# A change to a kernel

A Trainium2 kernel in raw Bass. Each change is traced through the code before it is run; then its result is given, and at the end why.

## The inputs

The reference program's inputs, by name, type and shape:

~~~text
x: float32 [64, 64, 512]
cond_1024: float32 [64, 256]
L0_cond_W3: float32 [256, 512]
L0_cond_b3: float32 [512]
L0_cond_W2: float32 [512, 512]
L0_cond_b2: float32 [512]
L0_ffn_W_base: float32 [512, 512]
L0_ffn_b_base: float32 [512]
L0_ffn_A_s: float32 [512, 16]
L0_ffn_B_s: float32 [16, 512]
L0_ffn_A_r: float32 [6, 512, 16]
L0_ffn_B_r: float32 [6, 16, 512]
L0_ffn_W_router: float32 [512, 6]
L0_ffn_b_router: float32 [6]
~~~

## The kernel

This version passes the check below. Parts that the changes do not touch are left out, as marked.

~~~python
import concourse.bass as bass
from concourse import mybir
from contextlib import ExitStack
def adaln_ffn(nc, x, cond, W3, b3, W2, b2, W_base, b_base, A_s, B_s, A_r, B_r, W_router, b_router, out):
    F32 = mybir.dt.float32
    F32R = mybir.dt.float32r
    ALU = mybir.AluOpType
    ACT = mybir.ActivationFunctionType
    AX = mybir.AxisListType
    P = 128
    B, N, D = x.shape
    Q = cond.shape[1]
    E, _, R = A_r.shape
    KC = D // P
    QC = Q // P
    TG = 512
    TT = TG // P
    BG = TG // N
    NG = B * N // TG
    S = 32
    NQ = P // S
    ONE = E
    SH = 16
    RO = 32
    WARM_LOAD, WARM_W3 = 9, 4
    assert ONE < SH and SH + R <= RO and RO + E * R == P and TT == KC and NG % 2 == 0 and NG >= 4
    x_groups = x.rearrange("b n d -> (b n) d").rearrange("(g t p) d -> g p t d", t=TT, p=P)
    x_quarters = x.rearrange("b n d -> (b n) d").rearrange("(g b i) (q f) -> g q i b f", b=TG // S, i=S, q=NQ)
    out_groups = out.rearrange("b n d -> (b n) d").rearrange("(g t p) d -> g p t d", t=TT, p=P)
    ctx = ExitStack()
    with ctx:
        def sb(name, shape, dt=F32):
            return ctx.enter_context(nc.sbuf_tensor(name, shape, dt))
        def bank(name):
            return ctx.enter_context(nc.psum_tensor(name, [P, 512], F32))
        def sem(name):
            return ctx.enter_context(nc.semaphore(name))
        edge = sb("edge", [P, 480])
        x_nat = [sb(f"x_nat{i}", [P, TT, D]) for i in range(2)]
        x_quart = [sb(f"x_quart{i}", [P, TG // S, KC * S]) for i in range(2)]
        xT = [sb(f"xT{i}", [P, TG]) for i in range(2)]
        out_nat = [sb(f"out_nat{i}", [P, TT, D]) for i in range(2)]
        x1_sum = sb("x1_sum", [P, KC, TG])
        x1_full = sb("x1_full", [P, KC, TG])
        x1_hi = [sb(f"x1_hi{i}", [P, KC, TG], F32R) for i in range(2)]
        x1_lo = [sb(f"x1_lo{i}", [P, KC, TG], F32R) for i in range(2)]
        y_hi = sb("y_hi", [P, KC, TG], F32R)
        y_lo = sb("y_lo", [P, KC, TG], F32R)
        h_sb = sb("h_sb", [P, TG])
        hw_full = sb("hw_full", [P, TG])
        hw_hi = sb("hw_hi", [P, TG], F32R)
        hw_lo = sb("hw_lo", [P, TG], F32R)
        W2_f = sb("W2_f", [P, KC, D])
        Wb_f = sb("Wb_f", [P, KC, D])
        Wd_f = sb("Wd_f", [P, KC, P])
        Wu_f = sb("Wu_f", [P, D])
        W2_hi = sb("W2_hi", [P, KC, D], F32R)
        W2_lo = sb("W2_lo", [P, KC, D], F32R)
        Wb_hi = sb("Wb_hi", [P, KC, D], F32R)
        Wb_lo = sb("Wb_lo", [P, KC, D], F32R)
# ... lines 61 to 68 left out
        vsum_head = sb("vsum_head", [P, KC, BG])
# ... lines 70 to 73 left out
        W3_sb = sb("W3_sb", [P, QC, D])
        cond_sb = sb("cond_sb", [B, Q])
        condT = sb("condT", [P, QC, B])
        qT = sb("qT", [P, KC, B])
        b3_sb = sb("b3_sb", [P, KC])
        b2_sb = sb("b2_sb", [P, KC])
        h_bias = sb("h_bias", [P, 1])
        ident = sb("ident", [P, P])
        earlier = sb("earlier", [P, E, E])
# ... lines 83 to 91 left out
        rden = sb("rden", [P, TT])
        w_full = sb("w_full", [P, TT, E])
        w_nat = sb("w_nat", [P, TT, S])
        w_pack = sb("w_pack", [P, TT, S], F32R)
        wT = sb("wT", [P, P])
        pick_one = sb("pick_one", [S, P])
        m2_ps = [bank(f"m2_ps{t}") for t in range(TT)]
        m1_ps = [bank(f"m1_ps{m}") for m in range(KC - 1)] + [m2_ps[2]]
        hT = bank("hT")
        q_ps = m1_ps
        head_ps = [m2_ps[0], m2_ps[1], m2_ps[3], hT]
        x_loaded = [sem(f"x_loaded{i}") for i in range(2)]
        head_loaded = [sem(f"head_loaded{t}") for t in range(TT)]
        head_turned = sem("head_turned")
        quart_loaded = [sem(f"quart_loaded{i}") for i in range(2)]
        stored = [sem(f"stored{i}") for i in range(2)]
        cond_loaded, W3_loaded, b3_loaded, b2_loaded = sem("cond_loaded"), sem("W3_loaded"), sem("b3_loaded"), sem("b2_loaded")
        W2_loaded = [sem(f"W2_loaded{c}") for c in range(KC)]
        Wb_loaded, Wd_loaded, Wu_loaded = sem("Wb_loaded"), sem("Wd_loaded"), sem("Wu_loaded")
        bias_loaded = sem("bias_loaded")
        idle_ready = sem("idle_ready")
        zeroed, ident_ready, const_ready = sem("zeroed"), sem("ident_ready"), sem("const_ready")
        bias_ready = sem("bias_ready")
        condT_done, condT_copied, q_done, qT_ready = sem("condT_done"), sem("condT_copied"), sem("q_done"), sem("qT_ready")
        W2_hi_ready, Wb_hi_ready, Wd_hi_ready, Wu_hi_ready = sem("W2_hi_ready"), sem("Wb_hi_ready"), sem("Wd_hi_ready"), sem("Wu_hi_ready")
        W2_lo_ready, Wb_lo_ready, Wd_lo_ready, Wu_lo_ready = sem("W2_lo_ready"), sem("Wb_lo_ready"), sem("Wd_lo_ready"), sem("Wu_lo_ready")
        vsum_head_ready = sem("vsum_head_ready")
        xT_ready, vsum_ready, x1_sum_ready, x1_full_ready = sem("xT_ready"), sem("vsum_ready"), sem("x1_sum_ready"), sem("x1_full_ready")
        x1_hi_ready, x1_lo_ready = sem("x1_hi_ready"), sem("x1_lo_ready")
        m1_done, y_full_ready, y_hi_ready, y_lo_ready = sem("m1_done"), sem("y_full_ready"), sem("y_hi_ready"), sem("y_lo_ready")
        h_done, h_ready = sem("h_done"), sem("h_ready")
# ... lines 123 to 128 left out
        GATE_STEPS = 9
        UP_TILES = (2, 0, 1, 3)
        block = ctx.enter_context(nc.Block())
        def per_batch(ap):
            return ap.rearrange("p (b n) -> p b n", n=N)
        def nth(g, par, unit):
            return (g + par) * (unit // 2)
        def turned(g, c):
            return KC * (g - 1) + c + 1
        def steps(eng, step):
            for g in range(3):
                step(g, g % 2)
            with eng.Fori(0, (NG - 4) // 2) as pair:
                for half in range(2):
                    step(pair * 2 + (3 + half), (3 + half) % 2)
            step(NG - 1, (NG - 1) % 2)
        def place(g):
            return tuple(isinstance(g, int) and g == n for n in (0, 1, NG - 1))
        def load_A_r(eng, chunks):
            for k in chunks:
                eng.dma_start(Wd_f[:, k, RO:P].rearrange("p (e r) -> p e r", r=R),
                              A_r[:, k * P:(k + 1) * P, :].rearrange("e p r -> p e r")).then_inc(Wd_loaded, 16)
        @block.sync
        def _(sp):
            def at(groups, g):
                if isinstance(g, int):
                    return groups[g]
                view = groups[bass.ds(g, 1)]
                return view.rearrange("a p t d -> (a p) t d") if len(view.shape) == 4 else \
                    view.rearrange("a q p t d -> (a q) p t d")
            def load_quarters(g, par):
                quarters = at(x_quarters, g)
                for q in range(NQ):
                    sp.dma_start(x_quart[par][q * S:(q + 1) * S, :, :], quarters[q]).then_inc(quart_loaded[par], 16)
            for t in range(TT):
                sp.dma_start(x_nat[0][:, t, :], x_groups[0][:, t, :]).then_inc(head_loaded[t], 16)
            sp.dma_start(W3_sb[:, :, :], W3.rearrange("(k p) d -> p k d", p=P)).then_inc(W3_loaded, 16)
            for c in range(KC):
                sp.dma_start(W2_f[:, c, :], W2.rearrange("(p c) n -> p c n", c=KC)[:, c, :]).then_inc(W2_loaded[c], 16)
            sp.dma_start(Wb_f[:, :, :], W_base.rearrange("(k p) d -> p k d", p=P)).then_inc(Wb_loaded, 16)
            sp.wait_ge(zeroed, 3)
            sp.dma_start(Wd_f[:, :, 0:E], W_router.rearrange("(k p) e -> p k e", p=P)).then_inc(Wd_loaded, 16)
            sp.dma_start(Wd_f[:, :, SH:SH + R], A_s.rearrange("(k p) r -> p k r", p=P)).then_inc(Wd_loaded, 16)
            load_A_r(sp, range(KC // 2, KC))
            load_quarters(1, 1)
            sp.dma_start(b2_sb[:, :], b2.rearrange("(k p) -> p k", p=P), allow_slow_non_contiguous=True).then_inc(b2_loaded, 16)
            sp.wait_ge(zeroed, 4)
            sp.dma_start(Wu_f[ONE:ONE + 1, :], b_base.rearrange("(a d) -> a d", a=1)).then_inc(Wu_loaded, 16)
            sp.dma_start(Wu_f[SH:SH + R, :], B_s).then_inc(Wu_loaded, 16)
            sp.dma_start(Wu_f[RO:P, :], B_r.rearrange("e r d -> (e r) d")).then_inc(Wu_loaded, 16)
            def store(g, par, added=(2, 3, 3, 4)):
                for t in range(TT):
                    sp.wait_ge(out_ready, TT * g + added[t])
                    sp.dma_start(at(out_groups, g)[:, t, :], out_nat[par][:, t, :]).then_inc(stored[par], 16)
            def step(g, par, first=False):
                if not (isinstance(g, int) and g + 2 >= NG):
                    if not first:
                        sp.wait_ge(xT_ready, turned(g, KC - 1))
                    load_quarters(g + 2, par)
                if not first:
                    store(g - 1, 1 - par)
                if not (isinstance(g, int) and g + 1 >= NG):
                    sp.dma_start(x_nat[1 - par][:, :, :], at(x_groups, g + 1)).then_inc(x_loaded[1 - par], 16)
                    sp.wait_ge(wT_ready, g + 1)
                    for q in range(NQ):
                        spread = wT[q * S:q * S + E, :].unsqueeze(1).to_broadcast([E, R, P])
                        sp.dma_start(gatesT[RO:P, q * P:(q + 1) * P], spread).then_inc(gates_spread, 16)
            step(0, 0, first=True)
            with sp.Fori(0, (NG - 4) // 2) as pair:
                for half in range(2):
                    step(pair * 2 + (1 + half), (1 + half) % 2)
            for g in range(NG - 3, NG):
                step(g, g % 2)
            store(NG - 1, (NG - 1) % 2, (1, 2, 3, 4))
            for par in range(2):
                sp.wait_ge(stored[par], 16 * TT * (NG // 2))
        @block.gpsimd
        def _(pool):
            nc.gpsimd.memset(ident[:, :], 0.0).then_inc(zeroed, 1)
            nc.gpsimd.memset(earlier[:, :, :], 1.0).then_inc(zeroed, 1)
            nc.gpsimd.memset(Wd_f[:, :, :], 0.0).then_inc(zeroed, 1)
            nc.gpsimd.memset(Wu_f[:, :], 0.0).then_inc(zeroed, 1)
            pool.wait_ge(zeroed, 2)
            nc.gpsimd.affine_select(out=ident[:, :], in_=ident[:, :], compare_op=ALU.not_equal, fill=1.0,
                                    base=0, pattern=[[-1, P]], channel_multiplier=1).then_inc(ident_ready, 1)
            nc.gpsimd.affine_select(out=earlier[:, :, :], in_=earlier[:, :, :], compare_op=ALU.is_gt, fill=0.0,
                                    base=0, pattern=[[1, E], [-1, E]], channel_multiplier=0).then_inc(const_ready, 1)
            nc.gpsimd.memset(w_pack[:, :, :].bitcast(F32), 0.0).then_inc(pick_step, 1)
            nc.gpsimd.memset(pick_one[:, :], 0.0).then_inc(pick_step, 1)
            nc.gpsimd.memset(w_nat[:, :, :], 0.0).then_inc(const_ready, 1)
            nc.gpsimd.memset(gatesT[0:RO, :], 1.0).then_inc(const_ready, 1)
            nc.gpsimd.memset(w_quads[:, :].bitcast(F32), 0.0).then_inc(const_ready, 1)
            pool.wait_ge(pick_step, 2)
            nc.gpsimd.memset(w_pack[:, :, 2 * E:2 * E + 1].bitcast(F32), 1.0).then_inc(const_ready, 1)
            experts = pick_one[:, RO:P].rearrange("p (e r) -> p e r", r=R)
            nc.gpsimd.affine_select(out=experts, in_=experts, compare_op=ALU.not_equal, fill=1.0,
                                    base=0, pattern=[[-1, E], [0, R]], channel_multiplier=1).then_inc(pick_step, 1)
            nc.gpsimd.affine_select(out=pick_one[:, 0:RO], in_=pick_one[:, 0:RO], compare_op=ALU.not_equal, fill=1.0,
                                    base=-2 * E, pattern=[[0, RO]], channel_multiplier=1).then_inc(pick_step, 1)
            pool.wait_ge(pick_step, 4)
            nc.gpsimd.affine_select(out=experts, in_=experts, compare_op=ALU.not_equal, fill=1.0,
                                    base=-E, pattern=[[-1, E], [0, R]], channel_multiplier=1).then_inc(pick_step, 1)
            def scale(g, c):
                n = KC * g + c
                pool.wait_ge(x1_sum_ready, n + 1)
                pool.wait_ge(x1_lo_ready, n + 1 - KC)
                nc.gpsimd.tensor_tensor(per_batch(x1_full[:, c, :]), per_batch(x1_sum[:, c, :]),
                                        qT[:, c, bass.ds(BG * g, BG)].unsqueeze(2).to_broadcast([P, BG, N]),
                                        ALU.mult).then_inc(x1_full_ready, 1)
            def W_rest(lo, full, hi, ready):
                nc.gpsimd.tensor_tensor(lo, full, hi.bitcast(F32), ALU.subtract).then_inc(ready, 1)
            for c in range(KC):
                pool.wait_ge(W2_hi_ready, c + 1)
                W_rest(W2_lo[:, c, :], W2_f[:, c, :], W2_hi[:, c, :], W2_lo_ready)
            pool.wait_ge(Wd_hi_ready, 1)
            W_rest(Wd_lo[:, :, :], Wd_f[:, :, :], Wd_hi[:, :, :], Wd_lo_ready)
            for k in range(KC):
                pool.wait_ge(Wb_hi_ready, k + 1)
                W_rest(Wb_lo[:, k, :], Wb_f[:, k, :], Wb_hi[:, k, :], Wb_lo_ready)
            scale(1, 0)
            scale(1, 1)
            pool.wait_ge(Wu_hi_ready, 1)
            W_rest(Wu_lo[:, :], Wu_f[:, :], Wu_hi[:, :], Wu_lo_ready)
            for c in range(2, KC):
                scale(1, c)
            with pool.Fori(2, NG) as g:
                for c in range(KC):
                    scale(g, c)
        @block.scalar
        def _(act):
            act.dma_start(cond_sb[:, :], cond).then_inc(cond_loaded, 16)
            act.dma_start(b3_sb[:, :], b3.rearrange("(p c) -> p c", c=KC)).then_inc(b3_loaded, 16)
            act.wait_ge(ident_ready, 1)
            nc.scalar.activation(h_bias[:, :], ident[:, ONE:ONE + 1], ACT.Copy).then_inc(bias_ready, 1)
            act.wait_ge(bias_ready, 1)
            act.dma_start(h_bias[0:E, :], b_router.rearrange("(e a) -> e a", a=1)).then_inc(bias_loaded, 16)
            def x1_split(g, par, c):
                act.wait_ge(x1_full_ready, KC * g + c + 1)
                nc.scalar.activation(x1_hi[par][:, c, :], x1_full[:, c, :], ACT.Copy).then_inc(x1_hi_ready, 1)
            def relu(g, m, first):
                n = KC * g + m
                act.wait_ge(m1_done, n + 1)
                nc.scalar.activation(y_hi[:, m, :], m1_ps[m][:, :], ACT.Relu,
                                     bias=b2_sb[:, m:m + 1]).then_inc(y_hi_ready, 1)
                nc.scalar.activation(m1_ps[m][:, :], m1_ps[m][:, :], ACT.Relu,
                                     bias=b2_sb[:, m:m + 1]).then_inc(y_full_ready, 1)
            act.wait_ge(condT_done, 1)
            nc.scalar.activation(condT[:, :, :], m1_ps[0][:, 0:QC * B].rearrange("p (k b) -> p k b", b=B), ACT.Copy).then_inc(condT_copied, 1)
            act.wait_ge(zeroed, 3)
            load_A_r(act, range(KC // 2))
            act.wait_ge(b3_loaded, 16)
            def q_relu(c):
                act.wait_ge(q_done, c + 1)
                nc.scalar.activation(qT[:, c, :], q_ps[c][:, 0:B], ACT.Relu,
                                     bias=b3_sb[:, c:c + 1]).then_inc(qT_ready, 1)
            def W2_split(c):
                act.wait_ge(W2_loaded[c], 16)
                nc.scalar.activation(W2_hi[:, c, :], W2_f[:, c, :], ACT.Copy).then_inc(W2_hi_ready, 1)
            def x1_split_head(c):
                act.wait_ge(x1_full_ready, c + 1)
                nc.scalar.activation(x1_hi[0][:, c, :], head_ps[c][:, :], ACT.Copy).then_inc(x1_hi_ready, 1)
            q_relu(0)
            W2_split(0)
            q_relu(1)
            x1_split_head(0)
            q_relu(2)
            x1_split_head(1)
            q_relu(3)
            W2_split(1)
            W2_split(2)
            x1_split_head(2)
            W2_split(3)
            act.wait_ge(Wd_loaded, 16 * (2 + KC))
            nc.scalar.activation(Wd_hi[:, :, :], Wd_f[:, :, :], ACT.Copy).then_inc(Wd_hi_ready, 1)
            x1_split_head(3)
            act.wait_ge(Wb_loaded, 16)
            for k in range(KC):
                nc.scalar.activation(Wb_hi[:, k, :], Wb_f[:, k, :], ACT.Copy).then_inc(Wb_hi_ready, 1)
            act.wait_ge(b2_loaded, 16)
            act.wait_ge(bias_loaded, 16)
            def pick_round():
                act.wait_ge(pick_step, 5)
                for q in range(NQ):
                    nc.scalar.activation(pick[q * S:(q + 1) * S, :], pick_one[:, :], ACT.Copy).then_inc(pick_ready, 1)
            def w_spread(g):
                act.wait_ge(wT_ready, NG)
                for q in range(NQ):
                    nc.scalar.activation(w_quads[q * S:(q + 1) * S, q * P:(q + 1) * P], wT[q * S:(q + 1) * S, :],
                                         ACT.Copy).then_inc(w_quads_ready, 1)
            def hw_split(toks, n):
                act.wait_ge(hw_ready, n)
                nc.scalar.activation(hw_hi[:, toks], hw_full[:, toks], ACT.Copy).then_inc(hw_hi_ready, 1)
            act.wait_ge(const_ready, 5)
            def step(g, par):
                first, second, last = place(g)
                def split(c):
                    if not last:
                        x1_split(g + 1, 1 - par, c)
                for m in range(KC):
                    relu(g, m, first)
                    if m == 0 and not first:
                        hw_split(slice(0, TG), g)
                    if not first and m >= (2 if second else 1):
                        split(m - (2 if second else 1))
                if first:
                    act.wait_ge(Wu_loaded, 48)
                    nc.scalar.activation(Wu_hi[:, :], Wu_f[:, :], ACT.Copy).then_inc(Wu_hi_ready, 1)
                    pick_round()
                act.wait_ge(h_done, g + 1)
                if not first:
                    act.wait_ge(logit_ready, g)
                for q in range(NQ):
                    nc.scalar.activation(h_head[q * S:(q + 1) * S, :], hT[0:S, q * P:(q + 1) * P], ACT.Identity,
                                         bias=h_bias[0:S, 0:1]).then_inc(h_head_ready, 1)
                if last:
                    nc.scalar.activation(h_sb[:, :], hT[:, :], ACT.Identity, bias=h_bias[:, 0:1]).then_inc(h_ready, 1)
                if first:
                    split(0)
                    split(1)
                if second:
                    split(2)
                act.wait_ge(logit_ready, g + 1)
                nc.scalar.activation(expo[:, :, :], logit[:, :, :], ACT.Exp).then_inc(expo_ready, 1)
                if first:
                    split(2)
                if last:
                    w_spread(g)
                split(3)
                if last:
                    hw_split(slice(0, TG // 2), g + 1)
                    hw_split(slice(TG // 2, TG), g + 2)
            steps(act, step)
        @block.vector
        def _(dve):
            nc.vector.memset(idle[:, :], 0.0).then_inc(idle_ready, 1)
            def turn_x(g, par, c):
                if c == 0:
                    dve.wait_ge(quart_loaded[par], nth(g, par, 16 * NQ))
                nc.vector.transpose(xT[c % 2][:, :], x_quart[par][:, :, :].rearrange("p b (i c) -> p c b i", c=KC)[:, c]).then_inc(xT_ready, 1)
            def sum_x(g, c):
                dve.wait_ge(xT_ready, turned(g, c))
                nc.vector.tensor_reduce(vsum[c % 2][:, :], per_batch(xT[c % 2][:, :]), AX.X,
                                        ALU.add).then_inc(vsum_ready, 1)
            def add_sum(g, c):
                dve.wait_ge(vsum_ready, turned(g, c))
                dve.wait_ge(x1_full_ready, KC * g + c + 1 - KC)
                nc.vector.scalar_tensor_tensor(
                    out=per_batch(x1_sum[:, c, :]), in0=per_batch(xT[c % 2][:, :]), scalar=float(N),
                    in1=vsum[c % 2][:, :].unsqueeze(2).to_broadcast([P, BG, N]),
                    op0=ALU.mult, op1=ALU.add).then_inc(x1_sum_ready, 1)
            def x1_rest(g, par, c):
                dve.wait_ge(x1_hi_ready, KC * g + c + 1)
                nc.vector.tensor_tensor(x1_lo[par][:, c, :], x1_full[:, c, :],
                                        x1_hi[par][:, c, :].bitcast(F32), ALU.subtract).then_inc(x1_lo_ready, 1)
            def y_rest(g, m):
                dve.wait_ge(y_full_ready, KC * g + m + 1)
                nc.vector.tensor_tensor(y_lo[:, m, :], m1_ps[m][:, :],
                                        y_hi[:, m, :].bitcast(F32), ALU.subtract).then_inc(y_lo_ready, 1)
            def sum_head(c):
                dve.wait_ge(head_turned, c + 1)
                nc.vector.tensor_reduce(vsum_head[:, c, :], per_batch(head_ps[c][:, :]), AX.X,
                                        ALU.add).then_inc(vsum_head_ready, 1)
                dve.wait_ge(vsum_head_ready, c + 1)
                nc.vector.scalar_tensor_tensor(
                    out=per_batch(head_ps[c][:, :]), in0=per_batch(head_ps[c][:, :]), scalar=float(N),
                    in1=vsum_head[:, c, :].unsqueeze(2).to_broadcast([P, BG, N]),
                    op0=ALU.mult, op1=ALU.add).then_inc(x1_sum_ready, 1)
            def scale_head(c):
                dve.wait_ge(qT_ready, c + 1)
                dve.wait_ge(x1_sum_ready, c + 1)
                nc.vector.tensor_tensor(per_batch(head_ps[c][:, :]), per_batch(head_ps[c][:, :]),
                                        qT[:, c, 0:BG].unsqueeze(2).to_broadcast([P, BG, N]),
                                        ALU.mult).then_inc(x1_full_ready, 1)
            def rest_head(c):
                dve.wait_ge(x1_hi_ready, c + 1)
                nc.vector.tensor_tensor(x1_lo[0][:, c, :], head_ps[c][:, :],
                                        x1_hi[0][:, c, :].bitcast(F32), ALU.subtract).then_inc(x1_lo_ready, 1)
            sum_head(0)
            sum_head(1)
            scale_head(0)
            scale_head(1)
            rest_head(0)
            sum_head(2)
            scale_head(2)
            rest_head(1)
            sum_head(3)
            scale_head(3)
            rest_head(2)
            rest_head(3)
            dve.wait_ge(const_ready, 5)
            def rank_experts(g):
                done = GATE_STEPS * g
                dve.wait_ge(h_head_ready, NQ * (g + 1))
                nc.vector.transpose(h_nat[:, :, :], h_head[:, :].rearrange("p (b i) -> p b i", i=S)).then_inc(gate_step, 1)
                dve.wait_ge(gate_step, done + 1)
                nc.vector.tensor_reduce(lmax[:, :], gate_logits, AX.X, ALU.max).then_inc(gate_step, 1)
                dve.wait_ge(gate_step, done + 2)
                nc.vector.tensor_tensor(logit[:, :, :], gate_logits,
                                        lmax[:, :].unsqueeze(2).to_broadcast([P, TT, E]),
                                        ALU.subtract).then_inc(logit_ready, 1)
                dve.wait_ge(logit_ready, g + 1)
                nc.vector.tensor_tensor(diff[:, :, :, :],
                                        logit[:, :, :].unsqueeze(2).to_broadcast([P, TT, E, E]),
                                        logit[:, :, :].unsqueeze(3).to_broadcast([P, TT, E, E]),
                                        ALU.subtract).then_inc(gate_step, 1)
                dve.wait_ge(gate_step, done + 3)
                flat = "p t e j -> p t (e j)"
                nc.vector.scalar_tensor_tensor(
                    out=tie[:, :, :, :].rearrange(flat), in0=diff[:, :, :, :].rearrange(flat), scalar=0.0,
                    in1=earlier[:, :, :].rearrange("p e j -> p (e j)").unsqueeze(1).to_broadcast([P, TT, E * E]),
                    op0=ALU.is_ge, op1=ALU.mult).then_inc(gate_step, 1)
                dve.wait_ge(gate_step, done + 4)
                nc.vector.scalar_tensor_tensor(
                    out=beats[:, :, :, :].rearrange(flat), in0=diff[:, :, :, :].rearrange(flat), scalar=0.0,
                    in1=tie[:, :, :, :].rearrange(flat), op0=ALU.is_gt, op1=ALU.max).then_inc(gate_step, 1)
                dve.wait_ge(gate_step, done + 5)
                nc.vector.tensor_reduce(rank[:, :, :], beats[:, :, :, :], AX.X, ALU.add).then_inc(gate_step, 1)
            def gates(g, last):
                done = GATE_STEPS * g
                dve.wait_ge(expo_ready, g + 1)
                nc.vector.tensor_reduce(den[:, :], expo[:, :, :], AX.X, ALU.add).then_inc(gate_step, 1)
                dve.wait_ge(gate_step, done + 7)
                nc.vector.scalar_tensor_tensor(out=expo_top[:, :, :], in0=rank[:, :, :], scalar=1.5,
# ... lines 452 to 467 left out
            def weigh(g):
                if not (isinstance(g, int) and g == 0):
                    dve.wait_ge(hw_hi_ready, g)
                dve.wait_ge(gates_spread, 16 * NQ * (g + 1))
                nc.vector.scalar_tensor_tensor(out=hw_full[:, :], in0=hT[:, :], scalar=h_bias[:, 0:1],
                                               in1=gatesT[:, :], op0=ALU.add, op1=ALU.mult).then_inc(hw_ready, 1)
            def weigh_last(toks):
                dve.wait_ge(hw_hi_ready, NG - 1)
                dve.wait_ge(h_ready, 1)
                dve.wait_ge(gates_done, 1)
                nc.vector.tensor_tensor(hw_full[:, toks], hT[:, toks], h_sb[:, toks], ALU.mult).then_inc(hw_ready, 1)
            def hw_rest(toks, n):
                dve.wait_ge(hw_hi_ready, n)
                nc.vector.tensor_tensor(hw_lo[:, toks], hw_full[:, toks], hw_hi[:, toks].bitcast(F32),
                                        ALU.subtract).then_inc(hw_lo_ready, 1)
# ... lines 483 to 496 left out
                def turn(*chunks):
                    for c in () if last else chunks:
                        turn_x(g + 1, 1 - par, c)
                def total(*chunks):
                    for c in () if last else chunks:
                        sum_x(g + 1, c)
                        add_sum(g + 1, c)
                def rest(*chunks):
                    for c in () if last else chunks:
                        x1_rest(g + 1, 1 - par, c)
                def weigh_before():
                    weigh(g - 1)
                def hw_rest_before():
                    hw_rest(slice(0, TG), g)
# ... lines 511 to 578 left out
        def _(pe):
            def keep_warm(n):
                for _ in range(n):
                    nc.tensor.matmul(m2_ps[2][:, :], idle[:, 0:P], idle[:, :], start=True, stop=True)
            pe.wait_ge(idle_ready, 1)
            keep_warm(WARM_LOAD)
            pe.wait_ge(ident_ready, 1)
            pe.wait_ge(cond_loaded, 16)
            for k in range(QC):
                last = nc.tensor.transpose(m1_ps[0][:, k * B:(k + 1) * B], cond_sb[:, k * P:(k + 1) * P], ident[0:B, 0:B])
            last.then_inc(condT_done, 1)
            for t in range(TT):
                pe.wait_ge(head_loaded[t], 16)
                for c in range(KC):
                    turn = nc.tensor.transpose(head_ps[c][:, t * P:(t + 1) * P],
                                               x_nat[0][:, t, :].rearrange("p (f c) -> p c f", c=KC)[:, c], ident[:, :])
                    if t == TT - 1:
                        turn.then_inc(head_turned, 1)
            keep_warm(WARM_W3)
            def product(psum, terms, start, stop):
                for i, (lhsT, rhs) in enumerate(terms):
                    mm = nc.tensor.matmul(psum, lhsT, rhs, start=start and i == 0,
                                          stop=stop and i == len(terms) - 1)
                return mm
            def m1(g, par, m):
# ... lines 604 to 606 left out
                for k in range(KC):
                    if m == 0:
                        pe.wait_ge(x1_lo_ready, KC * g + k + 1)
                    mm = product(m1_ps[m][:, :], [(W2_hi[:, k, cols], x1_hi[par][:, k, :]),
                                                 (W2_hi[:, k, cols], x1_lo[par][:, k, :]),
                                                 (W2_lo[:, k, cols], x1_hi[par][:, k, :])], k == 0, k == KC - 1)
                mm.then_inc(m1_done, 1)
            def q(c):
                for k in range(QC):
                    mm = nc.tensor.matmul(q_ps[c][:, 0:B], W3_sb[:, k, :].rearrange("p (f c) -> p c f", c=KC)[:, c],
                                          condT[:, k, :], start=(k == 0), stop=(k == QC - 1))
                mm.then_inc(q_done, 1)
            def m1_first():
                def chunk(m, k, W, x1):
                    return nc.tensor.matmul(m1_ps[m][:, :], W[:, k, m * P:(m + 1) * P], x1[0][:, k, :],
                                            start=k == 0 and W is W2_hi and x1 is x1_hi,
                                            stop=k == KC - 1 and x1 is x1_lo)
                for k in range(KC // 2):
                    pe.wait_ge(x1_hi_ready, k + 1)
                    pe.wait_ge(W2_hi_ready, k + 1)
                    for m in range(KC):
                        if k == 0:
                            pe.wait_ge(qT_ready, m + 1)
                        chunk(m, k, W2_hi, x1_hi)
                    pe.wait_ge(W2_lo_ready, k + 1)
                    for m in range(KC):
                        chunk(m, k, W2_lo, x1_hi)
                    pe.wait_ge(x1_lo_ready, k + 1)
                    for m in range(KC):
                        chunk(m, k, W2_hi, x1_lo)
                for tiles in ((0, 1), (2, 3)):
                    for k in range(KC // 2, KC):
                        pe.wait_ge(x1_hi_ready, k + 1)
                        pe.wait_ge(W2_lo_ready, k + 1)
                        for m in tiles:
                            chunk(m, k, W2_hi, x1_hi)
                            chunk(m, k, W2_lo, x1_hi)
                            pe.wait_ge(x1_lo_ready, k + 1)
                            last = chunk(m, k, W2_hi, x1_lo)
                            if k == KC - 1:
                                last.then_inc(m1_done, 1)
            def h(g, k, first):
                if k == 0 and first:
                    pe.wait_ge(Wd_lo_ready, 1)
                elif k == 0:
                    pe.wait_ge(hw_ready, g)
                pe.wait_ge(y_hi_ready, KC * g + k + 1)
                product(hT[:, :], [(Wd_hi[:, k, :], y_hi[:, k, :]),
                                   (Wd_lo[:, k, :], y_hi[:, k, :])], k == 0, False)
                pe.wait_ge(y_lo_ready, KC * g + k + 1)
                mm = product(hT[:, :], [(Wd_hi[:, k, :], y_lo[:, k, :])], False, k == KC - 1)
                if k == KC - 1:
                    mm.then_inc(h_done, 1)
            def m2(t, k, first):
                toks = slice(t * P, (t + 1) * P)
                if first and t == 0:
                    pe.wait_ge(Wb_lo_ready, k + 1)
                product(m2_ps[t][:, :], [(y_hi[:, k, toks], Wb_hi[:, k, :]),
                                        (y_hi[:, k, toks], Wb_lo[:, k, :]),
                                        (y_lo[:, k, toks], Wb_hi[:, k, :])], k == 0, False)
            def up(tiles, n):
                for i, t in enumerate(tiles):
                    toks = slice(t * P, (t + 1) * P)
                    if i == 0:
                        pe.wait_ge(hw_hi_ready, n)
                    product(m2_ps[t][:, :], [(hw_hi[:, toks], Wu_hi[:, :]),
                                            (hw_hi[:, toks], Wu_lo[:, :])], False, False)
                    if i == 0:
                        pe.wait_ge(hw_lo_ready, n)
                    product(m2_ps[t][:, :], [(hw_lo[:, toks], Wu_hi[:, :])], False, True).then_inc(m2_done, 1)
            def expand():
                pe.wait_ge(pick_ready, NQ)
                pe.wait_ge(h_ready, 1)
                pe.wait_ge(w_quads_ready, NQ)
                nc.tensor.matmul(hT[:, :], pick[:, :], w_quads[:, :], start=True, stop=True).then_inc(gates_done, 1)
            pe.wait_ge(W3_loaded, 16)
            pe.wait_ge(condT_copied, 1)
            for c in range(KC):
                q(c)
            def step(g, par):
                first, second, last = place(g)
                if first:
                    m1_first()
                else:
                    for m in range(KC - 1):
                        m1(g, par, m)
                    up(UP_TILES, g)
                    m1(g, par, KC - 1)
                for k in range(KC - 1):
                    h(g, k, first)
                    if first:
                        m2(0, k, first)
                if not first:
                    pe.wait_ge(out_ready, TT * (g - 1) + 2)
                    m2(0, 0, first)
                    m2(0, 1, first)
                h(g, KC - 1, first)
                if not first:
                    m2(0, 2, first)
                m2(0, 3, first)
                if not first:
                    pe.wait_ge(out_ready, TT * g)
                others = [(t, k) for t in range(1, TT) for k in range(KC)]
                if not last:
                    for t, k in others:
                        m2(t, k, first)
                    if first:
                        pe.wait_ge(Wu_lo_ready, 1)
                else:
                    for t, k in others[:-3]:
                        m2(t, k, first)
                    expand()
                    for t, k in others[-3:]:
                        m2(t, k, first)
                    up(range(TT // 2), g + 1)
                    up(range(TT // 2, TT), g + 2)
            steps(pe, step)
_INS = ['x', 'cond_1024', 'L0_cond_W3', 'L0_cond_b3', 'L0_cond_W2', 'L0_cond_b2', 'L0_ffn_W_base', 'L0_ffn_b_base',
        'L0_ffn_A_s', 'L0_ffn_B_s', 'L0_ffn_A_r', 'L0_ffn_B_r', 'L0_ffn_W_router', 'L0_ffn_b_router']
_OUTS = [((64, 64, 512), 'float32')]
def kernel(**inputs):
# ... lines 728 to 733 left out
    for name in _INS:
        a = _np.ascontiguousarray(inputs[name])
        arrays[f"in_{name}_dram"] = a
        args.append(nc.dram_tensor(f"in_{name}_dram", a.shape, _mybir.dt.from_np(a.dtype), kind="ExternalInput").ap())
    for i, (shape, dtype) in enumerate(_OUTS):
        dt = _mybir.dt.from_np(_np.dtype(dtype))
        args.append(nc.dram_tensor(f"out_{i}_dram", shape, dt, kind="ExternalOutput").ap())
# ... lines 741 to 744 left out
~~~

## The check

Each version is built for the chip and then run in the instruction-level simulator with its race detector on. The run must end, and the outputs must be finite and agree with the reference within bounds. A version can fail by a data race, a semaphore race, a deadlock, NaN or inf, wrong values, a read of memory that it has not written, or a refusal by the build. The simulator fills memory that was never written with NaN and refuses most reads of bytes that still belong to an earlier tile. The race detector takes semaphore waits and drains, with what follows from them, as order. Queue order serves between TensorE's matmuls and transposes, except in the row-tile case below; on another engine it does not order a compute instruction's write after an earlier compute instruction's read, whatever the distance. It also counts as data races, when nothing orders them, two engines on one PSUM bank and 32-partition quadrant, reads included; two matmuls from different row tiles of one tiling mode into one bank and quadrant; and two Pool instructions in which different Q7 cores both read or both write the same 16 partitions, the cores being counted from each operand's start partition. A wait on an engine's compute instruction covers its earlier compute instructions. Most reads of SBUF or PSUM bytes last written under another tensor's name are refused, padding included.

## Change 1, to the kernel above

~~~diff
--- before.py
+++ after.py
@@ -22,7 +22,7 @@
     ONE = E
     SH = 16
     RO = 32
-    WARM_LOAD, WARM_W3 = 9, 4
+    WARM_LOAD, WARM_COND, WARM_SUM = 7, 1, 4
     assert ONE < SH and SH + R <= RO and RO + E * R == P and TT == KC and NG % 2 == 0 and NG >= 4
     x_groups = x.rearrange("b n d -> (b n) d").rearrange("(g t p) d -> g p t d", t=TT, p=P)
     x_quarters = x.rearrange("b n d -> (b n) d").rearrange("(g b i) (q f) -> g q i b f", b=TG // S, i=S, q=NQ)
@@ -43,6 +43,7 @@
         x1_sum = sb("x1_sum", [P, KC, TG])
         x1_full = sb("x1_full", [P, KC, TG])
         x1_hi = [sb(f"x1_hi{i}", [P, KC, TG], F32R) for i in range(2)]
+        q_nat = x1_full[0:B, 0, :].rearrange("b (c f) -> b c f", c=KC)
         x1_lo = [sb(f"x1_lo{i}", [P, KC, TG], F32R) for i in range(2)]
         y_hi = sb("y_hi", [P, KC, TG], F32R)
         y_lo = sb("y_lo", [P, KC, TG], F32R)
@@ -95,17 +96,20 @@
         w_pack = sb("w_pack", [P, TT, S], F32R)
         wT = sb("wT", [P, P])
         pick_one = sb("pick_one", [S, P])
-        m2_ps = [bank(f"m2_ps{t}") for t in range(TT)]
+        head_ps = ctx.enter_context(nc.psum_tensor("head_ps", [P, 2, 2, 2, TG // 2], F32))
+        m2_ps = [head_ps[:, 0, 0].rearrange("p a n -> p (a n)"), head_ps[:, 0, 1].rearrange("p a n -> p (a n)"), bank("m2_ps2"),
+                 head_ps[:, 1, 0].rearrange("p a n -> p (a n)")]
         m1_ps = [bank(f"m1_ps{m}") for m in range(KC - 1)] + [m2_ps[2]]
-        hT = bank("hT")
-        q_ps = m1_ps
-        head_ps = [m2_ps[0], m2_ps[1], m2_ps[3], hT]
+        hT = head_ps[:, 1, 1].rearrange("p a n -> p (a n)")
+        q_ps, qT_ps = m1_ps[1], m1_ps[2]
+        def head_x(c):
+            return head_ps[:, c % 2, :, c // 2, :]
         x_loaded = [sem(f"x_loaded{i}") for i in range(2)]
         head_loaded = [sem(f"head_loaded{t}") for t in range(TT)]
         head_turned = sem("head_turned")
         quart_loaded = [sem(f"quart_loaded{i}") for i in range(2)]
         stored = [sem(f"stored{i}") for i in range(2)]
-        cond_loaded, W3_loaded, b3_loaded, b2_loaded = sem("cond_loaded"), sem("W3_loaded"), sem("b3_loaded"), sem("b2_loaded")
+        cond_loaded, W3_loaded, b3_loaded, b2_loaded = sem("cond_loaded"), [sem(f"W3_loaded{k}") for k in range(QC)], sem("b3_loaded"), sem("b2_loaded")
         W2_loaded = [sem(f"W2_loaded{c}") for c in range(KC)]
         Wb_loaded, Wd_loaded, Wu_loaded = sem("Wb_loaded"), sem("Wd_loaded"), sem("Wu_loaded")
         bias_loaded = sem("bias_loaded")
@@ -113,6 +117,7 @@
         zeroed, ident_ready, const_ready = sem("zeroed"), sem("ident_ready"), sem("const_ready")
         bias_ready = sem("bias_ready")
         condT_done, condT_copied, q_done, qT_ready = sem("condT_done"), sem("condT_copied"), sem("q_done"), sem("qT_ready")
+        q_copied, q_turned, half_sum_ready = sem("q_copied"), sem("q_turned"), sem("half_sum_ready")
         W2_hi_ready, Wb_hi_ready, Wd_hi_ready, Wu_hi_ready = sem("W2_hi_ready"), sem("Wb_hi_ready"), sem("Wd_hi_ready"), sem("Wu_hi_ready")
         W2_lo_ready, Wb_lo_ready, Wd_lo_ready, Wu_lo_ready = sem("W2_lo_ready"), sem("Wb_lo_ready"), sem("Wd_lo_ready"), sem("Wu_lo_ready")
         vsum_head_ready = sem("vsum_head_ready")
@@ -160,18 +165,18 @@
                 quarters = at(x_quarters, g)
                 for q in range(NQ):
                     sp.dma_start(x_quart[par][q * S:(q + 1) * S, :, :], quarters[q]).then_inc(quart_loaded[par], 16)
+            for k in range(QC):
+                sp.dma_start(W3_sb[:, k, :], W3[k * P:(k + 1) * P, :]).then_inc(W3_loaded[k], 16)
             for t in range(TT):
                 sp.dma_start(x_nat[0][:, t, :], x_groups[0][:, t, :]).then_inc(head_loaded[t], 16)
-            sp.dma_start(W3_sb[:, :, :], W3.rearrange("(k p) d -> p k d", p=P)).then_inc(W3_loaded, 16)
             for c in range(KC):
                 sp.dma_start(W2_f[:, c, :], W2.rearrange("(p c) n -> p c n", c=KC)[:, c, :]).then_inc(W2_loaded[c], 16)
             sp.dma_start(Wb_f[:, :, :], W_base.rearrange("(k p) d -> p k d", p=P)).then_inc(Wb_loaded, 16)
             sp.wait_ge(zeroed, 3)
             sp.dma_start(Wd_f[:, :, 0:E], W_router.rearrange("(k p) e -> p k e", p=P)).then_inc(Wd_loaded, 16)
             sp.dma_start(Wd_f[:, :, SH:SH + R], A_s.rearrange("(k p) r -> p k r", p=P)).then_inc(Wd_loaded, 16)
-            load_A_r(sp, range(KC // 2, KC))
+            load_A_r(sp, range(KC))
             load_quarters(1, 1)
-            sp.dma_start(b2_sb[:, :], b2.rearrange("(k p) -> p k", p=P), allow_slow_non_contiguous=True).then_inc(b2_loaded, 16)
             sp.wait_ge(zeroed, 4)
             sp.dma_start(Wu_f[ONE:ONE + 1, :], b_base.rearrange("(a d) -> a d", a=1)).then_inc(Wu_loaded, 16)
             sp.dma_start(Wu_f[SH:SH + R, :], B_s).then_inc(Wu_loaded, 16)
@@ -240,11 +245,15 @@
             for c in range(KC):
                 pool.wait_ge(W2_hi_ready, c + 1)
                 W_rest(W2_lo[:, c, :], W2_f[:, c, :], W2_hi[:, c, :], W2_lo_ready)
+            def Wb_rest(k):
+                pool.wait_ge(Wb_hi_ready, k + 1)
+                W_rest(Wb_lo[:, k, :], Wb_f[:, k, :], Wb_hi[:, k, :], Wb_lo_ready)
+            Wb_rest(0)
+            Wb_rest(1)
             pool.wait_ge(Wd_hi_ready, 1)
             W_rest(Wd_lo[:, :, :], Wd_f[:, :, :], Wd_hi[:, :, :], Wd_lo_ready)
-            for k in range(KC):
-                pool.wait_ge(Wb_hi_ready, k + 1)
-                W_rest(Wb_lo[:, k, :], Wb_f[:, k, :], Wb_hi[:, k, :], Wb_lo_ready)
+            Wb_rest(2)
+            Wb_rest(3)
             scale(1, 0)
             scale(1, 1)
             pool.wait_ge(Wu_hi_ready, 1)
@@ -258,6 +267,7 @@
         def _(act):
             act.dma_start(cond_sb[:, :], cond).then_inc(cond_loaded, 16)
             act.dma_start(b3_sb[:, :], b3.rearrange("(p c) -> p c", c=KC)).then_inc(b3_loaded, 16)
+            act.dma_start(b2_sb[:, :], b2.rearrange("(k p) -> p k", p=P), allow_slow_non_contiguous=True).then_inc(b2_loaded, 16)
             act.wait_ge(ident_ready, 1)
             nc.scalar.activation(h_bias[:, :], ident[:, ONE:ONE + 1], ACT.Copy).then_inc(bias_ready, 1)
             act.wait_ge(bias_ready, 1)
@@ -274,36 +284,35 @@
                                      bias=b2_sb[:, m:m + 1]).then_inc(y_full_ready, 1)
             act.wait_ge(condT_done, 1)
             nc.scalar.activation(condT[:, :, :], m1_ps[0][:, 0:QC * B].rearrange("p (k b) -> p k b", b=B), ACT.Copy).then_inc(condT_copied, 1)
-            act.wait_ge(zeroed, 3)
-            load_A_r(act, range(KC // 2))
             act.wait_ge(b3_loaded, 16)
             def q_relu(c):
-                act.wait_ge(q_done, c + 1)
-                nc.scalar.activation(qT[:, c, :], q_ps[c][:, 0:B], ACT.Relu,
+                act.wait_ge(q_turned, c + 1)
+                nc.scalar.activation(qT[:, c, :], qT_ps[:, c * B:(c + 1) * B], ACT.Relu,
                                      bias=b3_sb[:, c:c + 1]).then_inc(qT_ready, 1)
             def W2_split(c):
                 act.wait_ge(W2_loaded[c], 16)
                 nc.scalar.activation(W2_hi[:, c, :], W2_f[:, c, :], ACT.Copy).then_inc(W2_hi_ready, 1)
             def x1_split_head(c):
                 act.wait_ge(x1_full_ready, c + 1)
-                nc.scalar.activation(x1_hi[0][:, c, :], head_ps[c][:, :], ACT.Copy).then_inc(x1_hi_ready, 1)
-            q_relu(0)
+                nc.scalar.activation(x1_hi[0][:, c, :].rearrange("p (h n) -> p h n", h=2), head_x(c), ACT.Copy).then_inc(x1_hi_ready, 1)
+            def Wb_split(k):
+                nc.scalar.activation(Wb_hi[:, k, :], Wb_f[:, k, :], ACT.Copy).then_inc(Wb_hi_ready, 1)
+            for c in range(KC):
+                q_relu(c)
             W2_split(0)
-            q_relu(1)
             x1_split_head(0)
-            q_relu(2)
+            for c in range(1, KC):
+                W2_split(c)
             x1_split_head(1)
-            q_relu(3)
-            W2_split(1)
-            W2_split(2)
+            act.wait_ge(Wb_loaded, 16)
+            Wb_split(0)
+            Wb_split(1)
             x1_split_head(2)
-            W2_split(3)
+            Wb_split(2)
+            Wb_split(3)
             act.wait_ge(Wd_loaded, 16 * (2 + KC))
             nc.scalar.activation(Wd_hi[:, :, :], Wd_f[:, :, :], ACT.Copy).then_inc(Wd_hi_ready, 1)
             x1_split_head(3)
-            act.wait_ge(Wb_loaded, 16)
-            for k in range(KC):
-                nc.scalar.activation(Wb_hi[:, k, :], Wb_f[:, k, :], ACT.Copy).then_inc(Wb_hi_ready, 1)
             act.wait_ge(b2_loaded, 16)
             act.wait_ge(bias_loaded, 16)
             def pick_round():
@@ -384,37 +393,43 @@
                 dve.wait_ge(y_full_ready, KC * g + m + 1)
                 nc.vector.tensor_tensor(y_lo[:, m, :], m1_ps[m][:, :],
                                         y_hi[:, m, :].bitcast(F32), ALU.subtract).then_inc(y_lo_ready, 1)
-            def sum_head(c):
-                dve.wait_ge(head_turned, c + 1)
-                nc.vector.tensor_reduce(vsum_head[:, c, :], per_batch(head_ps[c][:, :]), AX.X,
+            def q_copy(chunks):
+                dve.wait_ge(q_done, 1)
+                nc.vector.tensor_copy(q_nat[:, chunks, :],
+                                      q_ps[0:B, :].rearrange("b (f c) -> b c f", c=KC)[:, chunks]).then_inc(q_copied, 1)
+            def sum_head(c, half, n):
+                x_half, some = head_x(c)[:, half], slice(half * (BG // 2), (half + 1) * (BG // 2))
+                dve.wait_ge(head_turned, KC * half + (c | 2) + 1)
+                nc.vector.tensor_reduce(vsum_head[:, c, some], per_batch(x_half), AX.X,
                                         ALU.add).then_inc(vsum_head_ready, 1)
-                dve.wait_ge(vsum_head_ready, c + 1)
+                dve.wait_ge(vsum_head_ready, n)
                 nc.vector.scalar_tensor_tensor(
-                    out=per_batch(head_ps[c][:, :]), in0=per_batch(head_ps[c][:, :]), scalar=float(N),
-                    in1=vsum_head[:, c, :].unsqueeze(2).to_broadcast([P, BG, N]),
-                    op0=ALU.mult, op1=ALU.add).then_inc(x1_sum_ready, 1)
+                    out=per_batch(x_half), in0=per_batch(x_half), scalar=float(N),
+                    in1=vsum_head[:, c, some].unsqueeze(2).to_broadcast([P, BG // 2, N]),
+                    op0=ALU.mult, op1=ALU.add).then_inc(half_sum_ready if half == 0 else x1_sum_ready, 1)
             def scale_head(c):
                 dve.wait_ge(qT_ready, c + 1)
+                dve.wait_ge(half_sum_ready, c + 1)
                 dve.wait_ge(x1_sum_ready, c + 1)
-                nc.vector.tensor_tensor(per_batch(head_ps[c][:, :]), per_batch(head_ps[c][:, :]),
-                                        qT[:, c, 0:BG].unsqueeze(2).to_broadcast([P, BG, N]),
-                                        ALU.mult).then_inc(x1_full_ready, 1)
+                x_both = head_x(c).rearrange("p h (b n) -> p h b n", n=N)
+                nc.vector.tensor_tensor(x_both, x_both, qT[:, c, 0:BG].rearrange("p (h b) -> p h b", h=2).unsqueeze(3)
+                                        .to_broadcast([P, 2, BG // 2, N]), ALU.mult).then_inc(x1_full_ready, 1)
             def rest_head(c):
                 dve.wait_ge(x1_hi_ready, c + 1)
-                nc.vector.tensor_tensor(x1_lo[0][:, c, :], head_ps[c][:, :],
-                                        x1_hi[0][:, c, :].bitcast(F32), ALU.subtract).then_inc(x1_lo_ready, 1)
-            sum_head(0)
-            sum_head(1)
+                halves = "p (h n) -> p h n"
+                nc.vector.tensor_tensor(x1_lo[0][:, c, :].rearrange(halves, h=2), head_x(c),
+                                        x1_hi[0][:, c, :].bitcast(F32).rearrange(halves, h=2), ALU.subtract).then_inc(x1_lo_ready, 1)
+            q_copy(slice(0, 1))
+            q_copy(slice(1, KC))
+            for c in range(KC):
+                sum_head(c, 0, c + 1)
+            sum_head(0, 1, KC + 1)
             scale_head(0)
-            scale_head(1)
-            rest_head(0)
-            sum_head(2)
-            scale_head(2)
-            rest_head(1)
-            sum_head(3)
-            scale_head(3)
-            rest_head(2)
-            rest_head(3)
+            for c in range(1, KC):
+                sum_head(c, 1, KC + c + 1)
+                rest_head(c - 1)
+                scale_head(c)
+            rest_head(KC - 1)
             dve.wait_ge(const_ready, 5)
             def rank_experts(g):
                 done = GATE_STEPS * g
@@ -587,14 +602,26 @@
             for k in range(QC):
                 last = nc.tensor.transpose(m1_ps[0][:, k * B:(k + 1) * B], cond_sb[:, k * P:(k + 1) * P], ident[0:B, 0:B])
             last.then_inc(condT_done, 1)
-            for t in range(TT):
-                pe.wait_ge(head_loaded[t], 16)
-                for c in range(KC):
-                    turn = nc.tensor.transpose(head_ps[c][:, t * P:(t + 1) * P],
-                                               x_nat[0][:, t, :].rearrange("p (f c) -> p c f", c=KC)[:, c], ident[:, :])
-                    if t == TT - 1:
-                        turn.then_inc(head_turned, 1)
-            keep_warm(WARM_W3)
+            def turn_head(tiles):
+                for t in tiles:
+                    pe.wait_ge(head_loaded[t], 16)
+                    for c in range(KC):
+                        turn = nc.tensor.transpose(head_x(c)[:, t // 2, (t % 2) * P:(t % 2 + 1) * P],
+                                                   x_nat[0][:, t, :].rearrange("p (f c) -> p c f", c=KC)[:, c], ident[:, :])
+                        if t % 2 == 1:
+                            turn.then_inc(head_turned, 1)
+            keep_warm(WARM_COND)
+            pe.wait_ge(condT_copied, 1)
+            for k in range(QC):
+                pe.wait_ge(W3_loaded[k], 16)
+                q = nc.tensor.matmul(q_ps[0:B, :], condT[:, k, :], W3_sb[:, k, :], start=(k == 0), stop=(k == QC - 1))
+            q.then_inc(q_done, 1)
+            turn_head(range(TT // 2))
+            for c in range(KC):
+                pe.wait_ge(q_copied, min(c + 1, 2))
+                nc.tensor.transpose(qT_ps[:, c * B:(c + 1) * B], q_nat[:, c, :], ident[0:B, 0:B]).then_inc(q_turned, 1)
+            turn_head(range(TT // 2, TT))
+            keep_warm(WARM_SUM)
             def product(psum, terms, start, stop):
                 for i, (lhsT, rhs) in enumerate(terms):
                     mm = nc.tensor.matmul(psum, lhsT, rhs, start=start and i == 0,
@@ -611,22 +638,17 @@
                                                  (W2_hi[:, k, cols], x1_lo[par][:, k, :]),
                                                  (W2_lo[:, k, cols], x1_hi[par][:, k, :])], k == 0, k == KC - 1)
                 mm.then_inc(m1_done, 1)
-            def q(c):
-                for k in range(QC):
-                    mm = nc.tensor.matmul(q_ps[c][:, 0:B], W3_sb[:, k, :].rearrange("p (f c) -> p c f", c=KC)[:, c],
-                                          condT[:, k, :], start=(k == 0), stop=(k == QC - 1))
-                mm.then_inc(q_done, 1)
             def m1_first():
                 def chunk(m, k, W, x1):
                     return nc.tensor.matmul(m1_ps[m][:, :], W[:, k, m * P:(m + 1) * P], x1[0][:, k, :],
                                             start=k == 0 and W is W2_hi and x1 is x1_hi,
                                             stop=k == KC - 1 and x1 is x1_lo)
-                for k in range(KC // 2):
+                for k in range(KC - 1):
                     pe.wait_ge(x1_hi_ready, k + 1)
                     pe.wait_ge(W2_hi_ready, k + 1)
                     for m in range(KC):
-                        if k == 0:
-                            pe.wait_ge(qT_ready, m + 1)
+                        if k == 0 and m == 2:
+                            pe.wait_ge(qT_ready, KC)
                         chunk(m, k, W2_hi, x1_hi)
                     pe.wait_ge(W2_lo_ready, k + 1)
                     for m in range(KC):
@@ -634,17 +656,14 @@
                     pe.wait_ge(x1_lo_ready, k + 1)
                     for m in range(KC):
                         chunk(m, k, W2_hi, x1_lo)
-                for tiles in ((0, 1), (2, 3)):
-                    for k in range(KC // 2, KC):
-                        pe.wait_ge(x1_hi_ready, k + 1)
-                        pe.wait_ge(W2_lo_ready, k + 1)
-                        for m in tiles:
-                            chunk(m, k, W2_hi, x1_hi)
-                            chunk(m, k, W2_lo, x1_hi)
-                            pe.wait_ge(x1_lo_ready, k + 1)
-                            last = chunk(m, k, W2_hi, x1_lo)
-                            if k == KC - 1:
-                                last.then_inc(m1_done, 1)
+                k = KC - 1
+                pe.wait_ge(x1_hi_ready, k + 1)
+                pe.wait_ge(W2_lo_ready, k + 1)
+                for m in range(KC):
+                    chunk(m, k, W2_hi, x1_hi)
+                    chunk(m, k, W2_lo, x1_hi)
+                    pe.wait_ge(x1_lo_ready, k + 1)
+                    chunk(m, k, W2_hi, x1_lo).then_inc(m1_done, 1)
             def h(g, k, first):
                 if k == 0 and first:
                     pe.wait_ge(Wd_lo_ready, 1)
@@ -679,10 +698,6 @@
                 pe.wait_ge(h_ready, 1)
                 pe.wait_ge(w_quads_ready, NQ)
                 nc.tensor.matmul(hT[:, :], pick[:, :], w_quads[:, :], start=True, stop=True).then_inc(gates_done, 1)
-            pe.wait_ge(W3_loaded, 16)
-            pe.wait_ge(condT_copied, 1)
-            for c in range(KC):
-                q(c)
             def step(g, par):
                 first, second, last = place(g)
                 if first:
~~~

### Trace

1. Hunks in order.
- Warm-up counts become 7, 1, 4; the target stays `m2_ps[2]`.
- `q_nat` is a new view of `x1_full[0:B, 0, :]`.
- `head_ps` becomes one PSUM tensor [P,2,2,2,256]. `m2_ps[0,1,3]` and `hT` are views of it. `q_ps = m1_ps[1]`, `qT_ps = m1_ps[2]`, and `head_x(c)` is new.
- `W3_loaded` becomes QC semaphores; `q_copied`, `q_turned`, `half_sum_ready` are new.
- SP: W3 loads per chunk and first, all of `A_r` loads here, `b2` leaves.
- Pool: `Wb_rest` is split around the Wd rest.
- ACT: the `b2` load arrives, `wait_ge(zeroed, 3)` and `load_A_r` leave, `q_relu` reads `qT_ps` on `q_turned`, the splits are reordered.
- DVE: `q_copy` is new, `sum_head` works per half, `scale_head` and `rest_head` use `head_x`.
- PE: `turn_head`, a q matmul group into `q_ps`, four transposes into `qT_ps`; the old `q` goes; the loops and `qT_ready` wait of `m1_first` change.

2. Numbers. The output is (64, 64, 512): B=64, N=64, D=512, KC=4, TT=4, BG=8, NG=8. The input name `cond_1024` gives Q=1024, QC=8.

3. PSUM space. `head_ps` holds 2·2·2·256·4 = 8192 bytes per partition, four banks. With `m2_ps2` and three `m1_ps` banks the total is 8 banks, 16384 bytes, equal to the limit. Index [i, j] is bank 2i+j of the tensor. `head_x(c)[:, half]` lies in bank (c%2, half), columns (c//2)·256 onward, so chunks 0 and 2 share banks, as do 1 and 3.

4. The q group. The matmuls write `q_ps[0:B, :]`, [64, 512] fp32, one bank, with lhsT [128, 64] and rhs [128, 512]. Each follows `wait_ge(W3_loaded[k], 16)`, and all follow `wait_ge(condT_copied, 1)`. `start` is set at k=0 only. `q_copy` waits `q_done >= 1`, has one PSUM input and writes SBUF. Is the bank overwritten under the DVE read? The next writer is `chunk(1, 0, ...)`, behind `x1_hi_ready >= 1`. ACT raises that after `x1_full_ready >= 1` from `scale_head(0)`, a DVE instruction later than both copies, so the chain covers it.

5. `q_nat`. The copies write chunk 0 (`q_copied` = 1) and chunks 1 to 3 (= 2), under the name `x1_full`. PE waits `min(c + 1, 2)` = 1, 2, 2, 2, which matches. The next writer of those bytes is Pool `scale(1, 0)`, behind `x1_sum_ready >= 5`. That increment comes from `add_sum`, after `scale_head(3)` waited `qT_ready >= 4`, which follows `q_turned >= 4`. The PE reads have completed by then. On values, `q_nat[b, c, f]` is column f·KC+c, the same order as `b3_sb[p, c]`.

6. `qT_ps`. The writer is
`nc.tensor.transpose(qT_ps[:, c * B:(c + 1) * B], q_nat[:, c, :], ident[0:B, 0:B]).then_inc(q_turned, 1)`
and the reader is
`act.wait_ge(q_turned, c + 1)` followed by the activation on `qT_ps[:, c * B:(c + 1) * B]`.
By hand: transpose 0 writes columns 0 to 63, transpose 1 columns 64 to 127, transpose 2 columns 128 to 191, transpose 3 columns 192 to 255. All lie in the single bank `m1_ps2`, on all 128 partitions.
`q_relu(0)` starts at `q_turned` = 1 and reads columns 0 to 63. Is it ordered against transpose 1? Forward, its wait covers transpose 0 and earlier PE work only. Backward, PE's only wait before transpose 1 is `q_copied >= 2`, raised by DVE behind `q_done` alone, with no link to `qT_ready`. ACT's earlier waits (`condT_done`, `b3_loaded`, `bias_ready`, `ident_ready`) all refer to work that precedes these transposes. So the ACT read and the PE writes 1, 2 and 3 are unordered. `q_relu(1)` stands the same way against 2 and 3, and `q_relu(2)` against 3; only `q_relu(3)` is clear.
The Trainium skill, "PSUM — Partial Sum Buffer", states that two engines on one bank and quadrant collide even at disjoint columns, and the check counts that pairing as a data race. In the passing code each c had its own bank `q_ps[c]`; that separation is gone.

7. Head transposes against DVE. `head_turned` counts 1 to 4 at t=1 (c=0..3) and 5 to 8 at t=3. `sum_head` waits `KC * half + (c | 2) + 1`: half 0 gives 3, 4, 3, 4 and half 1 gives 7, 8, 7, 8. Bank (0,0) is last written by t=1, c=2 (count 3); bank (1,0) at count 4; (0,1) at 7; (1,1) at 8. Tiles 2 and 3 write only half-1 banks while DVE works on half 0. Every read follows the last PE write into its bank.

8. DVE counts. `vsum_head_ready` waits run n = 1, 2, 3, 4, 5, then 6, 7, 8, in issue order. `half_sum_ready` reaches 4. `x1_sum_ready`, `x1_full_ready` and `x1_lo_ready` each still reach 4 for group 0, so later thresholds such as `KC * g + c + 1` keep their meaning. `scale_head(c)` waits on both halves before its in-place write.

9. ACT against DVE on the head banks. `x1_split_head(0)` reads banks (0,·) after `scale_head(0)`. DVE next touches (1,1) in `sum_head(1, 1)`, then `rest_head(0)` waits `x1_hi_ready >= 1` before returning to (0,·). `x1_split_head(1)` reads (1,·) while DVE does `sum_head(2, 1)` in (0,1); `rest_head(1)` waits for 2. `x1_split_head(2)` overlaps `sum_head(3, 1)` in (1,1), and `rest_head(2)` waits for 3. The last trip ends with `rest_head(3)` waiting for 4. The alternation keeps the two engines in different banks throughout.

10. `m1_first`. `m1_ps[0]` was read by the condT copy, covered by PE's earlier `condT_copied` wait. `m1_ps[2]` is first written after `wait_ge(qT_ready, KC)` at k=0, m=2. `start` falls on k=0 with `W2_hi`/`x1_hi`, `stop` on k=3 with `x1_lo`, and `m1_done` rises four times in order m=0..3. `h` and `m2` then overwrite head banks after `x1_lo_ready >= 4`, the last DVE read.

11. Removed waits. ACT loses `zeroed >= 3`, which guarded only its `A_r` loads; SP issues them behind its own `wait_ge(zeroed, 3)`. `Wd_loaded` receives 2 + 4 DMAs = 96, equal to `16 * (2 + KC)`. The old `W3_loaded` and `condT_copied` waits reappear before the q group. `b2_loaded >= 16` is still waited before the first `relu`.

12. Cycles. ACT's `q_relu` needs PE transposes, which need DVE copies, which need only `q_done`. Pool's `Wb_rest(0)`, `Wb_rest(1)` and Wd rest follow its W2 rests, and ACT produces their hi parts from DMA waits and DVE head work that does not depend on Pool. No cycle appears.

13. Parts of add_x, gates, kernel and step are left out; nothing above rests on them.

14. Weighing. Steps 3 to 5 and 7 to 12 close on printed waits. Step 6 does not: ACT's read of `qT_ps` at `q_turned` = 1 has no semaphore path to PE's three later transposes into the same bank and quadrants, on any schedule, and it is met early, before `m1_first`. A refusal by the build of the new PSUM views is only possible and is not shown by any printed line. The forecast is a data race in the form of a PSUM bank conflict on `m1_ps2`.

Verdict before the run: it fails with a data race (chance of passing: 5 in 100).

### Result

The version failed with a data race.

~~~text
PsumBankConflict: PSUM bank conflict (core 0): Activation READ(m1_ps2) and the earlier PE WRITE(m1_ps2) both use PSUM bank 7, partitions 0-31, and nothing orders them: the earlier instruction is PE instruction #24 and engine Activation is only synchronized with PE instructions through #21.
Prior Instruction I-1343 :  PE Matmult wait:S[q_copied]>=2 out=[dt.float32@m1_ps2_set+192:[[512, 128], [1, 64]]] in=[dt.float32@ident_set:[[128, 64], [1, 64]], dt.float32@x1_full_set+384:[[2048, 64], [1, 128]]] start_tensor_calc=True stop_tensor_calc=True is_transpose=True tile_size=(64, 128) tile_position=(0, 0)  update:S[q_turned]++1
Current Instruction I-410 : ACT Activation wait:S[q_turned]>=1 out=[dt.float32@qT_set:[[256, 128], [1, 64]]] in=[dt.float32@m1_ps2_set:[[512, 128], [1, 64]], dt.float32@b3_sb_set:[[4, 128], [1, 1]], 1, 0] func=ActivationFunctionType.Relu  update:S[qT_ready]++1
~~~

## Trying a fix

Step 6 found it: ACT's `q_relu(0)` reads `m1_ps2` at `q_turned` >= 1, synchronized only through PE #21, while PE #24, the `q_copied` >= 2 transpose at column 192, writes the same bank. All four reads must follow all four transposes.

~~~diff
--- before.py
+++ after.py
@@ -287,5 +287,5 @@
             act.wait_ge(b3_loaded, 16)
             def q_relu(c):
-                act.wait_ge(q_turned, c + 1)
+                act.wait_ge(q_turned, KC)
                 nc.scalar.activation(qT[:, c, :], qT_ps[:, c * B:(c + 1) * B], ACT.Relu,
                                      bias=b3_sb[:, c:c + 1]).then_inc(qT_ready, 1)
~~~

At `q_turned` >= 4 every transpose into `m1_ps2` is complete, and its next PE writer, `chunk(2, 0, ...)`, still waits `qT_ready` >= 4. No cycle appears: the transposes need only `q_copied`, raised by DVE before any `qT_ready` wait. Counts and space stay unchanged. The alternation of ACT and DVE over the head banks holds when retraced. The remaining risk is a fault hidden behind this one, perhaps through left-out lines, which seems small. Chance of passing: 91 in 100.

The patched version passed the check.

The run confirms that waiting for `q_turned` >= `KC` removes the race and that no second fault hid behind it; the patched version was not run on a chip. The patch cures the fault. With all four results in one bank it adds no more order than needed, and gives up only the overlap of `q_relu(0)` to `q_relu(2)` with the later transposes. The rest of the change stays.

## Why change 1 failed

The rule that decides the case is that two engines on one PSUM bank and quadrant need a semaphore order even at disjoint columns. The check states it, and the Trainium skill, "PSUM — Partial Sum Buffer", agrees. In the passing kernel each chunk had its own bank, `q_ps[c]`.

A chip is exposed too: that skill page reports a collision error, and mostly wrong data for the reader, when such accesses overlap in time; whether they overlap here is not run.

The trace in hindsight. Step 6 decided it, and it holds. Some side claims are false and leave the finding as it is: step 13 says that nothing above rests on the parts left out, though step 5 does, and step 12 says that the DVE head work does not depend on Pool, though the head transposes use `ident`, which Pool makes before its rests. Step 2 took Q=1024 from the name `cond_1024`, a guess that did not affect the finding. Step 5 relied on `add_sum` being issued after the head work, and its call sites are partly left out, so step 14 is wrong to say that step 5 closes on printed waits. The doubt in step 14 about a build refusal of the new PSUM views is settled: the failing version built and ran as far as the race, and the patched version passed in the simulator.

To carry over. When a change packs per-chunk PSUM results that had separate banks into column ranges of one bank, check each per-chunk wait of the reading engine against all of TensorE's later writes into that bank and quadrant, not only the write of its own columns.
